# Gated cross-attention and quantised feed-forward block, pipelined over batch groups

A Trainium2 kernel in raw Bass, and a series of changes to it. Each change is traced through the code, then its result is given.

The kernel takes the batch in groups of `GT = 4` sequences and runs a three-stage pipeline: step n does attention and the first quantisation for group n (`front`), the hidden layer and its normalisation for group n - 1 (`mid`), and the second product for group n - 2 (`tail`). Steps 0, 1, NG and NG + 1 are written out, and a `Fori` loop covers the steps between. Step 0 also quantises and transposes the two weight matrices. Each engine issues its own queue inside one `nc.Block`, and most SBUF tiles have a single copy that every group reuses. Beyond the issue order of each queue, order between engines, and between instructions of one engine, comes from semaphores that count upwards over the whole run and are mostly waited for at counts computed from the group and tile index.

## The inputs

The reference program's inputs, by name, type and shape:

~~~text
x: float32 [16, 128, 256]
ctx_2048: float32 [16, 128, 256]
mask_BxS2_bk0: bool [16, 128]
g_xattn: float32 [1]
g_ffn: float32 [1]
L0_ffn_w1: float32 [1024, 256]
L0_ffn_b1: float32 [1024]
L0_ffn_ln_g: float32 [1024]
L0_ffn_ln_b: float32 [1024]
L0_ffn_w2: float32 [256, 1024]
L0_ffn_b2: float32 [256]
~~~

## The kernel

This version passes the check below.

~~~python
from contextlib import ExitStack
import concourse.bass as bass
from concourse import mybir
F32 = mybir.dt.float32
F16 = mybir.dt.float16
BF16 = mybir.dt.bfloat16
U8 = mybir.dt.uint8
ALU = mybir.AluOpType
ACT = mybir.ActivationFunctionType
AX = mybir.AxisListType
P = 128
GT = 4
PARTS = 3
ZB = 3
KB = 16
MAGIC = 1536.0
ROUND32 = 1.5 * 2.0 ** 23
EPS = 1e-5
CLIP = 1e-5
QMAX = 127.0
MASKED = 1e30
LOWEST = -1e28
def gated_xattn_ffn(nc, x, ctx, mask, g_x, g_f, w1, b1, ln_g, ln_b, w2, b2, out):
    B, S, D = x.shape
    F = w1.shape[0]
    assert S == P and ctx.shape[1] == P and B % GT == 0 and D == 2 * P and F % P == 0
    NG = B // GT
    DC = D // P
    FC = F // P
    HALF = F // 2
    SCALE = float(D) ** -0.5
    x_g = x.rearrange("(n t) s d -> n s t d", t=GT)
    ctx_g = ctx.rearrange("(n t) m d -> n m t d", t=GT)
    out_g = out.rearrange("(n h t) s d -> n h s t d", h=2, t=GT // 2)
    with ExitStack() as stack:
        def sb(name, shape, dt=F32):
            return stack.enter_context(nc.sbuf_tensor(name, shape, dt))
        def bank(name, shape, dt=F32):
            return stack.enter_context(nc.psum_tensor(name, shape, dt))
        def sem(name):
            return stack.enter_context(nc.semaphore(name))
        ident = sb("ident", [P, P])
        ident16 = sb("ident16", [P, P], F16)
        identb = sb("identb", [P, P], BF16)
        ones = sb("ones", [P, P])
        ones_row = sb("ones_row", [1, P], BF16)
        zero_g = sb("zero_g", [P, GT])
        eps_g = sb("eps_g", [P, GT])
        power_g = sb("power_g", [P, GT])
        scale_g = sb("scale_g", [P, GT])
        nscale_g = sb("nscale_g", [P, GT])
        over_f = sb("over_f", [P, GT])
        mask_u8 = sb("mask_u8", [1, B * P], U8)
        mask_row = sb("mask_row", [1, B * P], BF16)
        gates = sb("gates", [P, 2])
        tg = sb("tg", [P, 2])
        w1_in = sb("w1_in", [P, FC, D])
        w2_in = sb("w2_in", [P, DC, F])
        w1_q = sb("w1_q", [P, FC, D], BF16)
        w2_q = sb("w2_q", [P, DC, F], BF16)
        w1T = sb("w1T", [P, DC, F], BF16)
        w2T = sb("w2T", [P, FC, D], BF16)
        absum8 = sb("absum8", [P, 2, FC])
        absum = sb("absum", [P, 2])
        wmean = sb("wmean", [P, 2])
        winv = sb("winv", [P, 2])
        unit1 = sb("unit1", [P, 1])
        unit2 = sb("unit2", [P, 1])
        b1_in = sb("b1_in", [FC, P])
        b1_rest = sb("b1_rest", [FC, 2, P])
        b1_part = sb("b1_part", [FC, PARTS, P], BF16)
        round_c = sb("round_c", [P, 1])
        b1_rows = sb("b1_rows", [KB, F], BF16)
        lng = sb("lng", [P, F])
        lnb = sb("lnb", [P, F])
        b2_in = sb("b2_in", [P, D])
        b2g = sb("b2g", [P, D])
        x_in = sb("x_in", [P, GT, D])
        ctx_in = sb("ctx_in", [P, GT, D])
        x_st = sb("x_st", [P, GT, 6])
        x_mv = sb("x_mv", [P, GT, 2])
        x_c = sb("x_c", [P, GT, D])
        minus_g = sb("minus_g", [P, GT])
        x_nm = sb("x_nm", [P, GT])
        m_nm = sb("m_nm", [P, GT])
        ve = sb("ve", [P, GT])
        rstd = sb("rstd", [P, GT])
        rs = sb("rs", [P, GT])
        nrs = sb("nrs", [P, GT])
        xcT = sb("xcT", [P, GT, 4, P])
        smax = sb("smax", [P, GT])
        nbias = sb("nbias", [P, GT])
        probs = sb("probs", [P, GT, P])
        den = sb("den", [P, GT])
        den1 = sb("den1", [P, GT])
        rden = sb("rden", [P, GT])
        rgate = sb("rgate", [P, GT])
        probsT = sb("probsT", [P, GT, P])
        x1 = sb("x1", [P, GT, D])
        m_st = sb("m_st", [P, GT, 6])
        m_mv = sb("m_mv", [P, GT, 2])
        x1_c = sb("x1_c", [P, GT, D])
        amax1 = sb("amax1", [P, GT])
        ve1 = sb("ve1", [P, GT])
        rstd1 = sb("rstd1", [P, GT])
        rr1 = sb("rr1", [P, GT])
        ms1 = sb("ms1", [P, GT])
        ms1e = sb("ms1e", [P, GT])
        rrms1 = sb("rrms1", [P, GT])
        f1 = sb("f1", [P, GT])
        nm1 = sb("nm1", [P, GT])
        cl1 = sb("cl1", [P, GT])
        rc1 = sb("rc1", [P, GT])
        c1 = sb("c1", [P, GT])
        a1 = sb("a1", [P, GT])
        inv_a1 = sb("inv_a1", [P, GT])
        q1 = sb("q1", [P, GT, D], F16)
        qT = sb("qT", [P, GT, DC, P], BF16)
        r_part = sb("r_part", [P, GT, KB], BF16)
        r_rest1 = sb("r_rest1", [P, GT])
        r_rest2 = sb("r_rest2", [P, GT])
        rT = sb("rT", [KB, GT, P], BF16)
        h_s = sb("h_s", [P, GT, F])
        h_g = sb("h_g", [P, GT, F])
        h_y = sb("h_y", [P, GT, F])
        sum_h = sb("sum_h", [P, GT])
        nmu = sb("nmu", [P, GT])
        sum_v = sb("sum_v", [P, GT])
        ve_h = sb("ve_h", [P, GT])
        ve_h2 = sb("ve_h2", [P, GT])
        rstd_h = sb("rstd_h", [P, GT])
        sum_y = sb("sum_y", [P, GT])
        amax2 = sb("amax2", [P, GT])
        ms2 = sb("ms2", [P, GT])
        ms2e = sb("ms2e", [P, GT])
        rrms2 = sb("rrms2", [P, GT])
        nm2 = sb("nm2", [P, GT])
        cl2 = sb("cl2", [P, GT])
        rc2 = sb("rc2", [P, GT])
        c2 = sb("c2", [P, GT])
        a2 = sb("a2", [P, GT])
        q2 = sb("q2", [P, GT, F], F16)
        q2T = sb("q2T", [P, 2, FC, P], BF16)
        res = sb("res", [P, B, D])
        ps_z = bank("ps_z", [P, ZB, HALF])
        ps_q2 = bank("ps_q2", [P, FC, P], F16)
        ps_o = bank("ps_o", [P, 512])
        ps_f = bank("ps_f", [P, 3, 512])
        ps_s = ps_f[:, 2, :].rearrange("p (t m) -> p t m", t=GT)
        ps_pt = ps_f[:, 0, :].rearrange("p (t s) -> p t s", t=GT)
        ps_v = ps_f[:, 1:3, :].rearrange("p b (t d) -> p (b t) d", t=2)
        ps_q = ps_f[:, 0, :].bitcast(F16).rearrange("p (t c s) -> p t c s", t=GT, c=DC)
        ps_r = ps_f[:, 1, 0:GT * P // 2].bitcast(BF16).rearrange("p (t s) -> p t s", t=GT)
        ps_w = ps_z[:, 0:2, :].rearrange("p b f -> p (b f)").bitcast(BF16)
        ps_w2 = (ps_z[:, 2, :].bitcast(BF16), ps_q2[:, :, :].rearrange("p k s -> p (k s)").bitcast(BF16))
        ps_m = ps_o[:, 0:2]
        ld_small, ld_mask, ld_b1, ld_gates, ld_rows = (sem(s) for s in
            ("ld_small", "ld_mask", "ld_b1", "ld_gates", "ld_rows"))
        ld_w1, ld_w2, ld_x, ld_ctx = sem("ld_w1"), sem("ld_w2"), sem("ld_x"), sem("ld_ctx")
        s_const, s_ident = sem("s_const"), sem("s_ident")
        s_maskrow, s_b1 = sem("s_maskrow"), sem("s_b1")
        s_b1rows = sem("s_b1rows")
        s_wa, s_wsum, s_wmean, s_wr, s_wq = (sem(s) for s in ("s_wa", "s_wsum", "s_wmean", "s_wr", "s_wq"))
        s_wt, s_wT = sem("s_wt"), sem("s_wT")
        s_tanh, s_b2g = sem("s_tanh"), sem("s_b2g")
        gate_xs, gate_ms, gate_xc, gate_x1c = sem("gate_xs"), sem("gate_ms"), sem("gate_xc"), sem("gate_x1c")
        s_nmx, s_nm1 = sem("s_nmx"), sem("s_nm1")
        s_wabs2, s_wround, s_wunit, s_b1part = sem("s_wabs2"), sem("s_wround"), sem("s_wunit"), sem("s_b1part")
        s_xst, s_xmv, s_xc, s_ve, s_rstd, s_rs = (sem(s) for s in
            ("s_xst", "s_xmv", "s_xc", "s_ve", "s_rstd", "s_rs"))
        s_tp, s_xcT, s_sc, s_smax, s_nb, s_exp = (sem(s) for s in
            ("s_tp", "s_xcT", "s_sc", "s_smax", "s_nb", "s_exp"))
        s_pt, s_probsT, s_pv, s_den, s_x1 = (sem(s) for s in ("s_pt", "s_probsT", "s_pv", "s_den", "s_x1"))
        s_mst, s_mmv, s_x1c, s_amax1 = (sem(s) for s in ("s_mst", "s_mmv", "s_x1c", "s_amax1"))
        s_pool1, s_f1, s_k1, s_a1, s_inv = (sem(s) for s in ("s_pool1", "s_f1", "s_k1", "s_a1", "s_inv"))
        s_q1, s_q1t, s_qT, s_rp, s_rpart, s_rt, s_rT = (sem(s) for s in
            ("s_q1", "s_q1t", "s_qT", "s_rp", "s_rpart", "s_rt", "s_rT"))
        s_z, s_silu, s_res = sem("s_z"), sem("s_silu"), sem("s_res")
        s_gelu, s_nmu, s_sv, s_t, s_y, s_sy, s_amax2 = (sem(s) for s in
            ("s_gelu", "s_nmu", "s_sv", "s_t", "s_y", "s_sy", "s_amax2"))
        s_vh, s_rstdh, s_ms2, s_rrms2, s_k2, s_c2 = (sem(s) for s in
            ("s_vh", "s_rstdh", "s_ms2", "s_rrms2", "s_k2", "s_c2"))
        s_q2, s_q2t, s_q2T, s_o, s_out, st_out = (sem(s) for s in
            ("s_q2", "s_q2t", "s_q2T", "s_o", "s_out", "st_out"))
        block = stack.enter_context(nc.Block())
        def bcast(ap, n):
            return ap.unsqueeze(2).broadcast_to([P, GT, n])
        def schedule(eng, step):
            step(0, True, False, False)
            step(1, True, True, False)
            with eng.Fori(2, NG) as n:
                step(n, True, True, True)
            step(NG, False, True, True)
            step(NG + 1, False, False, True)
        def dyn(tile, at, size=1):
            return tile[:, at:at + size] if isinstance(at, int) else tile[:, bass.ds(at, size)]
        @block.sync
        def _(sp):
            def load(n):
                if not (isinstance(n, int) and n == 0):
                    sp.wait_ge(s_x1, n * GT)
                sp.dma_start(x_in[:, :, :], x_g[bass.ds(n, 1)].rearrange("o s t d -> (o s) t d")).then_inc(ld_x, 16)
                sp.dma_start(ctx_in[:, :, :], ctx_g[bass.ds(n, 1)].rearrange("o m t d -> (o m) t d")).then_inc(ld_ctx, 16)
            def store(n):
                for h in range(2):
                    sp.wait_ge(s_out, n * GT + 2 * h + 2)
                    sp.dma_start(out_g[bass.ds(n, 1), h].rearrange("o s t d -> (o s) t d"),
                                 dyn(res, n * GT + 2 * h, 2)).then_inc(st_out, 16)
            load(0)
            sp.dma_start(w1_in[:, :, :], w1.rearrange("(k p) d -> p k d", p=P)).then_inc(ld_w1, 16)
            sp.dma_start(w2_in[:, :, :], w2.rearrange("(k p) i -> p k i", p=P)).then_inc(ld_w2, 16)
            load(1)
            load(2)
            with sp.Fori(2, NG - 1) as n:
                store(n - 2)
                load(n + 1)
            for n in range(NG - 3, NG):
                store(n)
            sp.wait_ge(st_out, 16 * 2 * NG)
        @block.gpsimd
        def _(pool):
            pool.memset(ident[:, :], 0.0).then_inc(s_const, 1)
            pool.memset(ident16[:, :], 0.0).then_inc(s_const, 1)
            pool.memset(identb[:, :], 0.0).then_inc(s_const, 1)
            pool.wait_ge(s_const, 3)
            for m in (ident, ident16, identb):
                pool.affine_select(out=m[:, :], in_=m[:, :], compare_op=ALU.not_equal, fill=1.0, base=0,
                                   pattern=[[-1, P]], channel_multiplier=1).then_inc(s_ident, 1)
            pool.memset(ones[:, :], 1.0).then_inc(s_const, 1)
            pool.memset(ones_row[:, :], 1.0).then_inc(s_const, 1)
            for tile, value in ((zero_g, 0.0), (eps_g, EPS), (power_g, -0.5), (scale_g, SCALE),
                                (nscale_g, -SCALE), (over_f, 1.0 / F), (minus_g, -1.0)):
                pool.memset(tile[:, :], value).then_inc(s_const, 1)
            pool.memset(r_part[:, :, :], 0.0).then_inc(s_const, 1)
            pool.memset(b1_rows[:, :], 0.0).then_inc(s_const, 1)
            pool.wait_ge(s_const, 14)
            def masks():
                pool.wait_ge(ld_mask, 16)
                pool.tensor_scalar(mask_row[:, :], mask_u8[:, :], -1.0, MASKED, ALU.add, ALU.mult).then_inc(s_maskrow, 1)
            def bias_parts():
                pool.wait_ge(ld_b1, 16)
                pool.tensor_copy(b1_part[:, 0, :], b1_in[:, :]).then_inc(s_b1, 1)
                pool.wait_ge(s_b1, 1)
                pool.tensor_tensor(b1_rest[:, 0, :], b1_in[:, :], b1_part[:, 0, :], ALU.subtract).then_inc(s_b1, 1)
                pool.wait_ge(s_b1, 2)
                pool.tensor_copy(b1_part[:, 1, :], b1_rest[:, 0, :]).then_inc(s_b1, 1)
                pool.wait_ge(s_b1, 3)
                pool.tensor_tensor(b1_rest[:, 1, :], b1_rest[:, 0, :], b1_part[:, 1, :], ALU.subtract).then_inc(s_b1, 1)
                pool.wait_ge(s_b1, 4)
                pool.tensor_copy(b1_part[:, 2, :], b1_rest[:, 1, :]).then_inc(s_b1part, 1)
                pool.wait_ge(s_tanh, 1)
                pool.wait_ge(ld_small, 16 * 3)
                pool.tensor_scalar(b2g[:, :], b2_in[:, :], tg[:, 1:2], 0.0, ALU.mult, ALU.add).then_inc(s_b2g, 1)
            def centre_x(n):
                pool.wait_ge(s_xmv, n + 1)
                pool.tensor_tensor(x_nm[:, :], x_mv[:, :, 0], minus_g[:, :], ALU.mult).then_inc(s_nmx, 1)
                pool.wait_ge(s_nmx, n + 1).then_inc(gate_xc, 1)
                for t in range(GT):
                    pool.tensor_scalar(x_c[:, t, :], x_in[:, t, :], x_nm[:, t:t + 1], 1.0, ALU.add, ALU.mult)\
                        .then_inc(s_xc, 1)
            def powers_x(n):
                pool.wait_ge(s_xmv, n + 1)
                pool.tensor_tensor(ve[:, :], x_mv[:, :, 1], eps_g[:, :], ALU.add).then_inc(s_ve, 1)
                pool.wait_ge(s_ve, n + 1)
                pool.tensor_tensor(rstd[:, :], ve[:, :], power_g[:, :], ALU.pow).then_inc(s_rstd, 1)
                pool.wait_ge(s_rstd, n + 1)
                pool.tensor_tensor(rs[:, :], rstd[:, :], scale_g[:, :], ALU.mult)
                pool.tensor_tensor(nrs[:, :], rstd[:, :], nscale_g[:, :], ALU.mult).then_inc(s_rs, 1)
            def centre_x1(n):
                pool.wait_ge(s_mmv, n + 1)
                pool.tensor_tensor(m_nm[:, :], m_mv[:, :, 0], minus_g[:, :], ALU.mult).then_inc(s_nm1, 1)
                pool.wait_ge(s_nm1, n + 1).then_inc(gate_x1c, 1)
                for t in range(GT):
                    pool.tensor_scalar(x1_c[:, t, :], x1[:, t, :], m_nm[:, t:t + 1], 1.0, ALU.add, ALU.mult)\
                        .then_inc(s_x1c, 1)
            def powers_x1(n):
                steps = 6
                pool.wait_ge(s_mmv, n + 1)
                pool.tensor_tensor(ve1[:, :], m_mv[:, :, 1], eps_g[:, :], ALU.add).then_inc(s_pool1, 1)
                pool.wait_ge(s_pool1, n * steps + 1)
                pool.tensor_tensor(rstd1[:, :], ve1[:, :], power_g[:, :], ALU.pow).then_inc(s_pool1, 1)
                pool.wait_ge(s_pool1, n * steps + 2)
                pool.tensor_tensor(rr1[:, :], rstd1[:, :], rstd1[:, :], ALU.mult).then_inc(s_pool1, 1)
                pool.wait_ge(s_pool1, n * steps + 3)
                pool.tensor_tensor(ms1[:, :], rr1[:, :], m_mv[:, :, 1], ALU.mult).then_inc(s_pool1, 1)
                pool.wait_ge(s_pool1, n * steps + 4)
                pool.tensor_tensor(ms1e[:, :], ms1[:, :], eps_g[:, :], ALU.add).then_inc(s_pool1, 1)
                pool.wait_ge(s_pool1, n * steps + 5)
                pool.tensor_tensor(rrms1[:, :], ms1e[:, :], power_g[:, :], ALU.pow).then_inc(s_pool1, 1)
                pool.wait_ge(s_pool1, n * steps + 6)
                pool.tensor_tensor(f1[:, :], rrms1[:, :], rstd1[:, :], ALU.mult).then_inc(s_f1, 1)
            def inverse_parts(n):
                steps = 4
                pool.wait_ge(s_inv, n + 1)
                pool.tensor_tensor(r_part[:, :, 0:3], bcast(inv_a1[:, :], PARTS), bcast(zero_g[:, :], PARTS),
                                   ALU.add).then_inc(s_rp, 1)
                pool.wait_ge(s_rp, n * steps + 1)
                pool.tensor_tensor(r_rest1[:, :], inv_a1[:, :], r_part[:, :, 0], ALU.subtract).then_inc(s_rp, 1)
                pool.wait_ge(s_rp, n * steps + 2)
                pool.tensor_tensor(r_part[:, :, 3:6], bcast(r_rest1[:, :], PARTS), bcast(zero_g[:, :], PARTS),
                                   ALU.add).then_inc(s_rp, 1)
                pool.wait_ge(s_rp, n * steps + 3)
                pool.tensor_tensor(r_rest2[:, :], r_rest1[:, :], r_part[:, :, 3], ALU.subtract).then_inc(s_rp, 1)
                pool.wait_ge(s_rp, n * steps + 4)
                pool.tensor_tensor(r_part[:, :, 6:9], bcast(r_rest2[:, :], PARTS), bcast(zero_g[:, :], PARTS),
                                   ALU.add).then_inc(s_rpart, 1)
            def residual(n):
                for t in range(GT):
                    pool.tensor_tensor(dyn(res, n * GT + t), x1[:, t:t + 1, :], b2g[:, :].unsqueeze(1), ALU.add)\
                        .then_inc(s_res, 1)
            def powers_h(n):
                pool.wait_ge(s_sv, (n + 1) * GT)
                pool.tensor_tensor(ve_h[:, :], sum_v[:, :], over_f[:, :], ALU.mult).then_inc(s_vh, 1)
                pool.wait_ge(s_vh, n * 2 + 1)
                pool.tensor_tensor(ve_h2[:, :], ve_h[:, :], eps_g[:, :], ALU.add).then_inc(s_vh, 1)
                pool.wait_ge(s_vh, n * 2 + 2)
                pool.tensor_tensor(rstd_h[:, :], ve_h2[:, :], power_g[:, :], ALU.pow).then_inc(s_rstdh, 1)
            def powers_y(n):
                pool.wait_ge(s_sy, (n + 1) * GT)
                pool.tensor_tensor(ms2[:, :], sum_y[:, :], over_f[:, :], ALU.mult).then_inc(s_ms2, 1)
                pool.wait_ge(s_ms2, n * 2 + 1)
                pool.tensor_tensor(ms2e[:, :], ms2[:, :], eps_g[:, :], ALU.add).then_inc(s_ms2, 1)
                pool.wait_ge(s_ms2, n * 2 + 2)
                pool.tensor_tensor(rrms2[:, :], ms2e[:, :], power_g[:, :], ALU.pow).then_inc(s_rrms2, 1)
            def step(n, front, mid, tail):
                if front:
                    centre_x(n)
                    powers_x(n)
                if tail:
                    powers_y(n - 2)
                if isinstance(n, int) and n == 0:
                    masks()
                    bias_parts()
                if front:
                    centre_x1(n)
                    powers_x1(n)
                if mid:
                    powers_h(n - 1)
                if front:
                    inverse_parts(n)
                    residual(n)
            schedule(pool, step)
        @block.scalar
        def _(act):
            act.dma_start(gates[:, 0:1], g_x.rearrange("(a n) -> a n", a=1).partition_broadcast(P)).then_inc(ld_gates, 16)
            act.dma_start(gates[:, 1:2], g_f.rearrange("(a n) -> a n", a=1).partition_broadcast(P)).then_inc(ld_gates, 16)
            act.dma_start(mask_u8[:, :], mask.rearrange("b m -> (b m)").rearrange("(a n) -> a n", a=1)).then_inc(ld_mask, 16)
            act.dma_start(b1_in[:, :], b1.rearrange("(k p) -> k p", p=P)).then_inc(ld_b1, 16)
            act.dma_start(b2_in[:, :], b2.rearrange("(a n) -> a n", a=1).partition_broadcast(P)).then_inc(ld_small, 16)
            act.dma_start(lng[:, :], ln_g.rearrange("(a n) -> a n", a=1).partition_broadcast(P)).then_inc(ld_small, 16)
            act.dma_start(lnb[:, :], ln_b.rearrange("(a n) -> a n", a=1).partition_broadcast(P)).then_inc(ld_small, 16)
            act.wait_ge(ld_gates, 32)
            act.activation(tg[:, :], gates[:, :], ACT.Tanh).then_inc(s_tanh, 1)
            def abs_w2():
                act.wait_ge(ld_w2, 16)
                for i in range(4):
                    act.activation(h_s[:, i // 2, (i % 2) * HALF:(i % 2 + 1) * HALF],
                                   w2_in[:, i // 2, (i % 2) * HALF:(i % 2 + 1) * HALF],
                                   ACT.Abs, accum_out=absum8[:, 1, i:i + 1]).then_inc(s_wabs2, 1)
            def round_weights():
                act.wait_ge(s_wunit, 1)
                for i, w_in in enumerate((w1_in, w2_in)):
                    flat = w_in[:, :, :].rearrange("p a b -> p (a b)")
                    act.activation(flat, flat, ACT.Identity, scale=winv[:, i:i + 1], bias=round_c[:, 0:1])\
                       .then_inc(s_wround, 1)
            def bias_rows():
                act.wait_ge(s_b1part, 1)
                for i in range(PARTS):
                    for j in range(PARTS):
                        act.dma_start(b1_rows[PARTS * i + j:PARTS * i + j + 1, :].rearrange("o (k p) -> o k p", p=P),
                                      b1_part[:, j, :]).then_inc(ld_rows, 16)
            def copy_xc(n, t):
                act.wait_ge(s_tp, n * GT + t + 1)
                act.activation(xcT[:, t, :, :].rearrange("p a b -> p (a b)"), ps_f[:, t % 2, :], ACT.Copy)\
                   .then_inc(s_xcT, 1)
            def softmax(n):
                act.wait_ge(s_nb, n + 1)
                for t in range(GT):
                    act.activation(probs[:, t, :], ps_s[:, t, :], ACT.Exp, bias=nbias[:, t:t + 1],
                                   scale=rs[:, t:t + 1], accum_out=den[:, t:t + 1]).then_inc(s_exp, 1)
            def copy_probs(n):
                act.wait_ge(s_pt, n + 1)
                act.activation(probsT[:, :, :], ps_pt, ACT.Copy).then_inc(s_probsT, 1)
            def silu(n, t):
                for h in range(2):
                    i = 2 * t + h
                    act.wait_ge(s_z, n * GT * 2 + i + 1)
                    act.activation(h_s[:, t, h * HALF:(h + 1) * HALF], ps_z[:, i % ZB, :], ACT.Silu,
                                   scale=a1[:, t:t + 1]).then_inc(s_silu, 1)
            def gelu(n, t):
                act.wait_ge(s_silu, (n * GT + t + 1) * 2)
                act.activation(h_g[:, t, :], h_s[:, t, :], ACT.Gelu, accum_out=sum_h[:, t:t + 1]).then_inc(s_gelu, 1)
            def variance(n, t):
                act.wait_ge(s_nmu, n + 1)
                act.activation(h_s[:, t, :], h_g[:, t, :], ACT.Square, bias=nmu[:, t:t + 1],
                               accum_out=sum_v[:, t:t + 1]).then_inc(s_sv, 1)
            def square(n, t):
                act.wait_ge(s_y, n * GT + t + 1)
                act.activation(h_g[:, t, :], h_y[:, t, :], ACT.Square, accum_out=sum_y[:, t:t + 1]).then_inc(s_sy, 1)
            def step(n, front, mid, tail):
                first = isinstance(n, int) and n == 0
                if tail:
                    for t in range(GT):
                        square(n - 2, t)
                for t in range(GT):
                    if front:
                        copy_xc(n, t)
                    if mid:
                        silu(n - 1, t)
                if first:
                    abs_w2()
                if front:
                    softmax(n)
                    copy_probs(n)
                if first:
                    round_weights()
                    bias_rows()
                if mid:
                    for t in range(GT):
                        gelu(n - 1, t)
                    for t in range(GT):
                        variance(n - 1, t)
            schedule(act, step)
        @block.tensor
        def _(pe):
            def weight_sums():
                pe.wait_ge(s_wsum, 1)
                pe.matmul(ps_m, ones[:, :], absum[:, :], start=True, stop=True).then_inc(s_wmean, 1)
            def turn_weights():
                pe.wait_ge(s_wq, 1)
                for k in range(FC):
                    for c in range(DC):
                        last = pe.transpose(ps_w[:, c * F + k * P:c * F + (k + 1) * P], w1_q[:, k, c * P:(c + 1) * P],
                                            identb[:, :])
                last.then_inc(s_wt, 1)
                pe.wait_ge(s_wq, 2)
                for k in range(FC):
                    for c in range(DC):
                        at = (k * DC + c) * P
                        last = pe.transpose(ps_w2[at // F][:, at % F:at % F + P], w2_q[:, c, k * P:(k + 1) * P],
                                            identb[:, :])
                last.then_inc(s_wt, 1)
            def turn(n, t):
                if t == 0:
                    pe.wait_ge(ld_ctx, 16 * (n + 1))
                    if not (isinstance(n, int) and n == 0):
                        pe.wait_ge(s_qT, n)
                        pe.wait_ge(s_rT, n)
                pe.wait_ge(s_xc, n * GT + t + 1)
                if t >= 2:
                    pe.wait_ge(s_xcT, n * GT + t - 1)
                for c in range(DC):
                    pe.transpose(ps_f[:, t % 2, c * P:(c + 1) * P], x_c[:, t, c * P:(c + 1) * P], ident[:, :])
                for c in range(DC):
                    last = pe.transpose(ps_f[:, t % 2, (2 + c) * P:(3 + c) * P], ctx_in[:, t, c * P:(c + 1) * P],
                                        ident[:, :])
                last.then_inc(s_tp, 1)
            def scores(n, t):
                pe.wait_ge(s_xcT, n * GT + t + 1)
                pe.matmul(ps_s[:, t, :], xcT[:, t, 0, :], xcT[:, t, 2, :], start=True, stop=False)
                pe.matmul(ps_s[:, t, :], xcT[:, t, 1, :], xcT[:, t, 3, :], start=False, stop=False)
                pe.matmul(ps_s[:, t, :], ones_row[:, :], dyn(mask_row, (n * GT + t) * P, P), start=False, stop=True)\
                  .then_inc(s_sc, 1)
            def turn_probs(n):
                for t in range(GT):
                    pe.wait_ge(s_exp, n * GT + t + 1)
                    last = pe.transpose(ps_pt[:, t, :], probs[:, t, :], ident[:, :])
                last.then_inc(s_pt, 1)
            def read_out(n):
                pe.wait_ge(s_probsT, n + 1)
                for t in range(GT):
                    pe.matmul(ps_v[:, t, :], probsT[:, t, :], ctx_in[:, t, :], start=True, stop=True).then_inc(s_pv, 1)
            def quantised(n):
                for t in range(GT):
                    pe.wait_ge(s_q1, n * GT + t + 1)
                    for c in range(DC):
                        last = pe.transpose(ps_q[:, t, c, :], q1[:, t, c * P:(c + 1) * P], ident16[:, :])
                last.then_inc(s_q1t, 1)
                pe.wait_ge(s_rpart, n + 1)
                for t in range(GT):
                    last = pe.transpose(ps_r[0:KB, t, :], r_part[:, t, :], identb[:, :])
                last.then_inc(s_rt, 1)
            def hidden(n, t):
                if t == 0:
                    pe.wait_ge(s_qT, n + 1)
                    pe.wait_ge(s_rT, n + 1)
                for h in range(2):
                    i = 2 * t + h
                    if i >= ZB:
                        pe.wait_ge(s_silu, n * GT * 2 + i - ZB + 1)
                    elif not (isinstance(n, int) and n == 0):
                        pe.wait_ge(s_silu, n * GT * 2)
                    z = ps_z[:, i % ZB, :]
                    for c in range(DC):
                        pe.matmul(z, qT[:, t, c, :], w1T[:, c, h * HALF:(h + 1) * HALF], start=(c == 0), stop=False)
                    pe.matmul(z, rT[:, t, :], b1_rows[:, h * HALF:(h + 1) * HALF], start=False, stop=True)\
                      .then_inc(s_z, 1)
            def turn_q2(n, t):
                pe.wait_ge(s_q2, n * GT + t + 1)
                if t:
                    pe.wait_ge(s_q2T, n * GT + t)
                for k in range(FC):
                    last = pe.transpose(ps_q2[:, k, :], q2[:, t, k * P:(k + 1) * P], ident16[:, :])
                last.then_inc(s_q2t, 1)
            def result(n, t):
                pe.wait_ge(s_q2T, n * GT + t + 1)
                if t:
                    pe.wait_ge(s_out, n * GT + t)
                for k in range(FC):
                    last = pe.matmul(ps_o[:, 0:D], q2T[:, t % 2, k, :], w2T[:, k, :], start=(k == 0), stop=(k == FC - 1))
                last.then_inc(s_o, 1)
            def step(n, front, mid, tail):
                first = isinstance(n, int) and n == 0
                for t in range(GT):
                    if mid:
                        hidden(n - 1, t)
                    if front:
                        turn(n, t)
                        if first and t == 0:
                            pe.wait_ge(s_maskrow, 1)
                        if t:
                            scores(n, t - 1)
                if front:
                    scores(n, GT - 1)
                if first:
                    weight_sums()
                if tail:
                    turn_q2(n - 2, 0)
                    turn_q2(n - 2, 1)
                    result(n - 2, 0)
                if front:
                    turn_probs(n)
                if tail:
                    turn_q2(n - 2, 2)
                    result(n - 2, 1)
                if front:
                    read_out(n)
                if tail:
                    turn_q2(n - 2, 3)
                    result(n - 2, 2)
                    result(n - 2, 3)
                if first:
                    turn_weights()
                if front:
                    quantised(n)
                if first:
                    pe.wait_ge(ld_rows, 16 * PARTS * PARTS)
                    pe.wait_ge(s_wT, 3)
            pe.wait_ge(s_const, 14)
            pe.wait_ge(s_ident, 3)
            schedule(pe, step)
        @block.vector
        def _(dve):
            def x_stats(n):
                dve.wait_ge(ld_x, 16 * (n + 1))
                for t in range(GT):
                    last = dve.bn_stats(x_st[:, t, :], x_in[:, t, :])
                last.then_inc(s_xst, 1)
                dve.wait_ge(s_xst, n + 1).then_inc(gate_xs, 1)
                for t in range(GT):
                    last = dve.bn_aggr(x_mv[:, t, :], x_st[:, t, :])
                last.then_inc(s_xmv, 1)
            def row_max(n):
                dve.wait_ge(s_sc, (n + 1) * GT)
                dve.tensor_reduce(smax[:, :], ps_s, AX.X, ALU.max).then_inc(s_smax, 1)
                dve.wait_ge(s_rs, n + 1)
                dve.wait_ge(s_smax, n + 1)
                dve.scalar_tensor_tensor(out=nbias[:, :], in0=smax[:, :], scalar=LOWEST, in1=nrs[:, :],
                                         op0=ALU.max, op1=ALU.mult).then_inc(s_nb, 1)
            def gate(n):
                dve.wait_ge(s_exp, (n + 1) * GT)
                dve.tensor_scalar(den1[:, :], den[:, :], 0.5, None, ALU.max).then_inc(s_den, 1)
                dve.wait_ge(s_den, n * 3 + 1)
                dve.reciprocal(rden[:, :], den1[:, :]).then_inc(s_den, 1)
                dve.wait_ge(s_den, n * 3 + 2)
                dve.tensor_scalar(rgate[:, :], rden[:, :], tg[:, 0:1], None, ALU.mult).then_inc(s_den, 1)
            def attended(n):
                dve.wait_ge(s_den, n * 3 + 3)
                if not (isinstance(n, int) and n == 0):
                    dve.wait_ge(s_res, n * GT)
                for t in range(GT):
                    dve.wait_ge(s_pv, n * GT + 2 * (t // 2) + 2)
                    dve.scalar_tensor_tensor(out=x1[:, t, :], in0=ps_v[:, t, :], scalar=rgate[:, t:t + 1],
                                             in1=x_in[:, t, :], op0=ALU.mult, op1=ALU.add).then_inc(s_x1, 1)
                dve.wait_ge(s_x1, (n + 1) * GT)
                for t in range(GT):
                    last = dve.bn_stats(m_st[:, t, :], x1[:, t, :])
                last.then_inc(s_mst, 1)
                dve.wait_ge(s_mst, n + 1).then_inc(gate_ms, 1)
                for t in range(GT):
                    last = dve.bn_aggr(m_mv[:, t, :], m_st[:, t, :])
                last.then_inc(s_mmv, 1)
            def row_max1(n):
                dve.wait_ge(s_x1c, (n + 1) * GT)
                dve.tensor_reduce(amax1[:, :], x1_c[:, :, :], AX.X, ALU.max, apply_absolute_value=True).then_inc(s_amax1, 1)
            def scales1(n):
                dve.wait_ge(s_f1, n + 1)
                dve.wait_ge(s_amax1, n + 1)
                dve.tensor_tensor(nm1[:, :], amax1[:, :], f1[:, :], ALU.mult).then_inc(s_k1, 1)
                dve.wait_ge(s_k1, n * 3 + 1)
                dve.tensor_scalar(cl1[:, :], nm1[:, :], CLIP, None, ALU.max).then_inc(s_k1, 1)
                dve.wait_ge(s_k1, n * 3 + 2)
                dve.reciprocal(rc1[:, :], cl1[:, :]).then_inc(s_k1, 1)
                if not (isinstance(n, int) and n == 0):
                    dve.wait_ge(s_silu, n * GT * 2)
                else:
                    dve.wait_ge(s_wunit, 1)
                dve.tensor_scalar(a1[:, :], cl1[:, :], unit1[:, 0:1], None, ALU.mult).then_inc(s_a1, 1)
                dve.wait_ge(s_k1, n * 3 + 3)
                dve.scalar_tensor_tensor(out=c1[:, :], in0=rc1[:, :], scalar=QMAX, in1=f1[:, :],
                                         op0=ALU.mult, op1=ALU.mult).then_inc(s_a1, 1)
                dve.wait_ge(s_a1, n * 2 + 1)
                dve.reciprocal(inv_a1[:, :], a1[:, :]).then_inc(s_inv, 1)
            def quantise1(n):
                dve.wait_ge(s_a1, n * 2 + 2)
                for t in range(GT):
                    dve.tensor_scalar(q1[:, t, :], x1_c[:, t, :], c1[:, t:t + 1], MAGIC, ALU.mult, ALU.add).then_inc(s_q1, 1)
            def copy1(n):
                dve.wait_ge(s_q1t, n + 1)
                dve.tensor_scalar(qT[:, :, :, :].rearrange("p t c s -> p (t c s)"),
                                  ps_q.rearrange("p t c s -> p (t c s)"), MAGIC, None, ALU.subtract)\
                   .then_inc(s_qT, 1)
                dve.wait_ge(s_rt, n + 1)
                dve.tensor_copy(rT[:, :, :], ps_r[0:KB, :, :]).then_inc(s_rT, 1)
            def mean(n):
                dve.wait_ge(s_gelu, (n + 1) * GT)
                dve.tensor_scalar(nmu[:, :], sum_h[:, :], -1.0 / F, None, ALU.mult).then_inc(s_nmu, 1)
            def norm(n, t):
                dve.wait_ge(s_nmu, n + 1)
                dve.scalar_tensor_tensor(out=h_y[:, t, :], in0=h_g[:, t, :], scalar=nmu[:, t:t + 1], in1=lng[:, :],
                                         op0=ALU.add, op1=ALU.mult).then_inc(s_t, 1)
            def norm2(n, t):
                dve.wait_ge(s_rstdh, n + 1)
                dve.wait_ge(s_t, n * GT + t + 1)
                dve.scalar_tensor_tensor(out=h_y[:, t, :], in0=h_y[:, t, :], scalar=rstd_h[:, t:t + 1], in1=lnb[:, :],
                                         op0=ALU.mult, op1=ALU.add).then_inc(s_y, 1)
            def row_max2(n, t):
                dve.wait_ge(s_y, n * GT + t + 1)
                dve.tensor_reduce(amax2[:, t:t + 1], h_y[:, t, :], AX.X, ALU.max, apply_absolute_value=True)\
                   .then_inc(s_amax2, 1)
            def scales2(n):
                dve.wait_ge(s_rrms2, n + 1)
                dve.wait_ge(s_amax2, (n + 1) * GT)
                dve.tensor_tensor(nm2[:, :], amax2[:, :], rrms2[:, :], ALU.mult).then_inc(s_k2, 1)
                dve.wait_ge(s_k2, n * 3 + 1)
                dve.tensor_scalar(cl2[:, :], nm2[:, :], CLIP, None, ALU.max).then_inc(s_k2, 1)
                dve.wait_ge(s_k2, n * 3 + 2)
                dve.reciprocal(rc2[:, :], cl2[:, :]).then_inc(s_k2, 1)
                dve.tensor_scalar(a2[:, :], cl2[:, :], unit2[:, 0:1], None, ALU.mult).then_inc(s_c2, 1)
                dve.wait_ge(s_k2, n * 3 + 3)
                dve.scalar_tensor_tensor(out=c2[:, :], in0=rc2[:, :], scalar=QMAX, in1=rrms2[:, :],
                                         op0=ALU.mult, op1=ALU.mult).then_inc(s_c2, 1)
            def quantise2(n, t):
                dve.wait_ge(s_c2, n * 2 + 2)
                dve.tensor_scalar(q2[:, t, :], h_y[:, t, :], c2[:, t:t + 1], MAGIC, ALU.mult, ALU.add).then_inc(s_q2, 1)
            def copy2(n, t):
                dve.wait_ge(s_q2t, n * GT + t + 1)
                if t >= 2:
                    dve.wait_ge(s_o, n * GT + t - 1)
                dve.tensor_scalar(q2T[:, t % 2, :, :].rearrange("p k s -> p (k s)"),
                                  ps_q2[:, :, :].rearrange("p k s -> p (k s)"), MAGIC, None, ALU.subtract)\
                   .then_inc(s_q2T, 1)
            def finish(n, t):
                dve.wait_ge(s_o, n * GT + t + 1)
                dve.wait_ge(s_res, n * GT + t + 1)
                at = dyn(res, n * GT + t)
                dve.scalar_tensor_tensor(out=at, in0=ps_o[:, 0:D].unsqueeze(1), scalar=a2[:, t:t + 1],
                                         in1=at, op0=ALU.mult, op1=ALU.add).then_inc(s_out, 1)
            def abs_w1():
                dve.wait_ge(ld_w1, 16)
                dve.tensor_reduce(absum8[:, 0, :], w1_in[:, :, :], AX.X, ALU.add, apply_absolute_value=True).then_inc(s_wa, 1)
            def weight_scales():
                dve.wait_ge(s_wabs2, 4)
                dve.wait_ge(s_wa, 1)
                dve.tensor_reduce(absum[:, 0:1], absum8[:, 0, :], AX.X, ALU.add)
                dve.tensor_reduce(absum[:, 1:2], absum8[:, 1, 0:4], AX.X, ALU.add).then_inc(s_wsum, 1)
                dve.wait_ge(s_wmean, 1)
                dve.tensor_scalar(wmean[:, :], ps_m, 1.0 / (F * D), CLIP, ALU.mult, ALU.max).then_inc(s_wa, 1)
                dve.wait_ge(s_wa, 2)
                dve.tensor_scalar(unit1[:, :], wmean[:, 0:1], 1.0 / QMAX, None, ALU.mult)
                dve.wait_ge(s_tanh, 1)
                dve.tensor_scalar(unit2[:, :], wmean[:, 1:2], 1.0 / QMAX, tg[:, 1:2], ALU.mult, ALU.mult)
                dve.reciprocal(winv[:, :], wmean[:, :]).then_inc(s_wunit, 1)
            def clip_weights(i):
                dve.wait_ge(s_wround, i + 1)
                w_in, w_q = ((w1_in, w1_q), (w2_in, w2_q))[i]
                dve.tensor_scalar(w_q[:, :, :].rearrange("p a b -> p (a b)"), w_in[:, :, :].rearrange("p a b -> p (a b)"),
                                  ROUND32, 1.0, ALU.subtract, ALU.min).then_inc(s_wq, 1)
            def copy_weights():
                dve.wait_ge(s_wt, 1)
                dve.tensor_scalar(w1T[:, :, :].rearrange("p a b -> p (a b)"), ps_w, -1.0, None, ALU.max).then_inc(s_wT, 1)
                dve.wait_ge(s_wt, 2)
                w2T_flat = w2T[:, :, :].rearrange("p a b -> p (a b)")
                for i in range(2):
                    dve.tensor_scalar(w2T_flat[:, i * F:(i + 1) * F], ps_w2[i], -1.0, None, ALU.max).then_inc(s_wT, 1)
            def step(n, front, mid, tail):
                m, k = n - 1, n - 2
                first = isinstance(n, int) and n == 0
                if front:
                    x_stats(n)
                if first:
                    dve.memset(round_c[:, :], ROUND32)
                    abs_w1()
                if tail:
                    for t in range(GT):
                        row_max2(k, t)
                    scales2(k)
                    for t in range(GT):
                        quantise2(k, t)
                if front:
                    row_max(n)
                if tail:
                    copy2(k, 0)
                    copy2(k, 1)
                    finish(k, 0)
                if first:
                    weight_scales()
                if front:
                    gate(n)
                if tail:
                    copy2(k, 2)
                    finish(k, 1)
                if front:
                    attended(n)
                if tail:
                    copy2(k, 3)
                    finish(k, 2)
                if first:
                    clip_weights(0)
                    clip_weights(1)
                if mid:
                    if isinstance(n, int) and n == 1:
                        dve.wait_ge(ld_small, 16 * 3)
                    mean(m)
                    norm(m, 0)
                    norm(m, 1)
                if tail:
                    finish(k, 3)
                if front:
                    row_max1(n)
                if mid:
                    norm(m, 2)
                if front:
                    scales1(n)
                    quantise1(n)
                if first:
                    copy_weights()
                if mid:
                    norm(m, 3)
                    norm2(m, 0)
                if front:
                    copy1(n)
                if mid:
                    norm2(m, 1)
                    norm2(m, 2)
                    norm2(m, 3)
            schedule(dve, step)
_INS = ['x', 'ctx_2048', 'mask_BxS2_bk0', 'g_xattn', 'g_ffn', 'L0_ffn_w1', 'L0_ffn_b1', 'L0_ffn_ln_g', 'L0_ffn_ln_b',
        'L0_ffn_w2', 'L0_ffn_b2']
def kernel(**inputs):
    import numpy as _np
    import concourse.bacc as _bacc
    from concourse import mybir as _mybir
    from concourse.bass_utils import run_bass_kernel_spmd as _run
    nc = _bacc.Bacc("TRN2", target_bir_lowering=False, num_devices=1)
    arrays, args = {}, []
    for name in _INS:
        a = _np.ascontiguousarray(inputs[name])
        arrays[f"in_{name}_dram"] = a
        args.append(nc.dram_tensor(f"in_{name}_dram", a.shape, _mybir.dt.from_np(a.dtype), kind="ExternalInput").ap())
    shape = inputs['x'].shape
    args.append(nc.dram_tensor("out_0_dram", shape, _mybir.dt.float32, kind="ExternalOutput").ap())
    gated_xattn_ffn(nc, *args)
    r = _run(nc, [arrays], core_ids=[0])
    return r.results[0]["out_0_dram"]
~~~

## The check

Each version is built for the chip and then run in the instruction-level simulator with its race detector on. The run must end, and the outputs must be finite and agree with the reference within bounds. A version can fail by a data race (a PSUM bank conflict among them), a semaphore race, a deadlock, NaN or inf, wrong values, a read of memory that it has not written, or a refusal by the build. The simulator fills memory that was never written with NaN and refuses most reads of bytes that still belong to an earlier tile.

## Change 1, to the kernel above

~~~diff
--- before.py
+++ after.py
@@ -420,6 +420,8 @@
                         gelu(n - 1, t)
                     for t in range(GT):
                         variance(n - 1, t)
+                    for t in range(GT):
+                        square(n - 1, t)
             schedule(act, step)
         @block.tensor
         def _(pe):
@@ -520,6 +522,9 @@
                             pe.wait_ge(s_maskrow, 1)
                         if t:
                             scores(n, t - 1)
+                    if tail:
+                        turn_q2(n - 2, t)
+                        result(n - 2, t)
                 if front:
                     scores(n, GT - 1)
                 if first:
~~~

The change adds square(n - 1, t) after variance on the scalar engine and turn_q2(n - 2, t) with result(n - 2, t) inside the tensor loop, leaving the existing calls in place. Two things are to be checked: whether s_sy, s_q2t and s_o advance once per tile, and whether the s_q2T wait of result(n - 2, 0) can be met before scores(n, 3) is issued.

`s_sy` gets four counts per group from the squares after `variance(n - 1, t)` and four more at the head of the next step; `s_q2t` and `s_o` also have two calls per tile. None advances once per tile. In step 1 `square(0, 0)` writes tile 0 of `h_g`, and step 2 opens with `square(0, 0)` again. Its wait is `s_y` at 1, reached before the first one ran. The squares of tiles 1 to 3 in between wait for `s_y` alone, and the scalar queue never waits for `s_sy`. The second write of `h_g` is not ordered behind the first.

In step 2 `result(0, 0)` waits for `s_q2T` at 1, from `copy2(0, 0)`. That stands behind `row_max(2)`, which waits for `s_sc` at 12 and so for `scores(2, 3)`, issued after the loop that holds `result(0, 0)`. This circle is a second fault and stops a chip too. The race is met first, because the repeated square finds its wait met and runs, while a deadlock shows only once everything is parked.

Verdict: it fails with a data race.

Result: the version failed with a data race.

~~~text
RaceCondition: Single-core race (core 0)
WRITE(h_g) without proper synchronization with prior op WRITE(h_g) which is Activation instruction #58, but this WRITE is only synchronized with Activation instructions through #57.
Prior Instruction I-481 : ACT Activation wait:S[s_y]>=1 out=[dt.float32@h_g_set:[[4096, 128], [1, 1024]], dt.float32@sum_y_set:[[4, 128], [1, 1]]] in=[dt.float32@h_y_set:[[4096, 128], [1, 1024]], 0, 1, 0] func=ActivationFunctionType.Square  update:S[s_sy]++1
Current Instruction I-500 : ACT Activation wait:S[s_y]>=R[Activation_tmp_497] out=[dt.float32@h_g_set:[[4096, 128], [1, 1024]], dt.float32@sum_y_set:[[4, 128], [1, 1]]] in=[dt.float32@h_y_set:[[4096, 128], [1, 1024]], 0, 1, 0] func=ActivationFunctionType.Square  update:S[s_sy]++1
~~~

## Change 2, to the kernel above

~~~diff
--- before.py
+++ after.py
@@ -325,19 +325,20 @@
             def step(n, front, mid, tail):
                 if front:
                     centre_x(n)
-                    powers_x(n)
                 if tail:
                     powers_y(n - 2)
+                if front:
+                    powers_x(n)
                 if isinstance(n, int) and n == 0:
                     masks()
                     bias_parts()
                 if front:
                     centre_x1(n)
                     powers_x1(n)
+                    inverse_parts(n)
                 if mid:
                     powers_h(n - 1)
                 if front:
-                    inverse_parts(n)
                     residual(n)
             schedule(pool, step)
         @block.scalar
@@ -398,21 +399,26 @@
                 act.wait_ge(s_y, n * GT + t + 1)
                 act.activation(h_g[:, t, :], h_y[:, t, :], ACT.Square, accum_out=sum_y[:, t:t + 1]).then_inc(s_sy, 1)
             def step(n, front, mid, tail):
-                first = isinstance(n, int) and n == 0
-                if tail:
-                    for t in range(GT):
-                        square(n - 2, t)
-                for t in range(GT):
-                    if front:
-                        copy_xc(n, t)
-                    if mid:
-                        silu(n - 1, t)
-                if first:
+                if mid:
+                    silu(n - 1, 0)
+                    silu(n - 1, 1)
+                if front:
+                    copy_xc(n, 0)
+                if mid:
+                    silu(n - 1, 2)
+                if front:
+                    copy_xc(n, 1)
+                if mid:
+                    silu(n - 1, 3)
+                if front:
+                    copy_xc(n, 2)
+                    copy_xc(n, 3)
+                if isinstance(n, int) and n == 0:
                     abs_w2()
                 if front:
                     softmax(n)
                     copy_probs(n)
-                if first:
+                if isinstance(n, int) and n == 0:
                     round_weights()
                     bias_rows()
                 if mid:
@@ -420,6 +426,8 @@
                         gelu(n - 1, t)
                     for t in range(GT):
                         variance(n - 1, t)
+                    for t in range(GT):
+                        square(n - 1, t)
             schedule(act, step)
         @block.tensor
         def _(pe):
@@ -520,6 +528,9 @@
                             pe.wait_ge(s_maskrow, 1)
                         if t:
                             scores(n, t - 1)
+                    if tail:
+                        turn_q2(n - 2, t)
+                        result(n - 2, t)
                 if front:
                     scores(n, GT - 1)
                 if first:
@@ -702,29 +713,27 @@
                     dve.memset(round_c[:, :], ROUND32)
                     abs_w1()
                 if tail:
-                    for t in range(GT):
-                        row_max2(k, t)
                     scales2(k)
-                    for t in range(GT):
-                        quantise2(k, t)
+                    quantise2(k, 0)
+                    quantise2(k, 1)
+                    copy2(k, 0)
+                    quantise2(k, 2)
+                    copy2(k, 1)
+                    finish(k, 0)
+                    quantise2(k, 3)
+                    copy2(k, 2)
+                    finish(k, 1)
+                    copy2(k, 3)
+                    finish(k, 2)
                 if front:
                     row_max(n)
                 if tail:
-                    copy2(k, 0)
-                    copy2(k, 1)
-                    finish(k, 0)
+                    finish(k, 3)
                 if first:
                     weight_scales()
                 if front:
                     gate(n)
-                if tail:
-                    copy2(k, 2)
-                    finish(k, 1)
-                if front:
                     attended(n)
-                if tail:
-                    copy2(k, 3)
-                    finish(k, 2)
                 if first:
                     clip_weights(0)
                     clip_weights(1)
@@ -734,8 +743,6 @@
                     mean(m)
                     norm(m, 0)
                     norm(m, 1)
-                if tail:
-                    finish(k, 3)
                 if front:
                     row_max1(n)
                 if mid:
@@ -751,9 +758,13 @@
                 if front:
                     copy1(n)
                 if mid:
+                    row_max2(m, 0)
                     norm2(m, 1)
+                    row_max2(m, 1)
                     norm2(m, 2)
+                    row_max2(m, 2)
                     norm2(m, 3)
+                    row_max2(m, 3)
             schedule(dve, step)
 _INS = ['x', 'ctx_2048', 'mask_BxS2_bk0', 'g_xattn', 'g_ffn', 'L0_ffn_w1', 'L0_ffn_b1', 'L0_ffn_ln_g', 'L0_ffn_ln_b',
         'L0_ffn_w2', 'L0_ffn_b2']
~~~

The change reorders the Pool, scalar and vector steps, moves square and row_max2 one step earlier, and adds turn_q2 and result calls to the tensor loop beside the existing ones. Two things are to be checked: whether powers_y(n - 2) has read sum_y before square(n - 1, t) writes it, and whether s_q2t and s_o advance once per tile as copy2 and finish count them.

`square(n - 1, t)` writes `sum_y` after `s_y` from `norm2(m, t)`, which waits for `s_rstdh` at n from `powers_h(n - 1)`. Earlier in that Pool step, `powers_y(n - 2)` waits for `s_ms2` of the multiply that reads `sum_y`. The read is complete before the square.

`turn_q2(n - 2, t)` and `result(n - 2, t)` stand in the loop and again after it, so `s_q2t` and `s_o` advance by 8 per group where `copy2` and `finish` count 4. In step 2 the loop's results bring `s_o` to 4. After `scores(2, 3)` come `turn_q2(0, 0)`, `turn_q2(0, 1)` and a second `result(0, 0)`; their `s_q2` and `s_q2T` counts are already met, and `result` waits for `s_out` only `if t:`. Meanwhile `finish(0, 3)`, behind `row_max(2)`, passes `s_o` at 4 and reads `ps_o[:, 0:D]`. Nothing orders that read against the new matmuls into the same bank; where the two meet in time, the Trainium skill ("PSUM — Partial Sum Buffer") makes it a collision on the chip.

Verdict: it fails with a data race.

Result: the version failed with a data race.

~~~text
PsumBankConflict: PSUM bank conflict (core 0): DVE READ(ps_o) and the earlier PE WRITE(ps_o) both use PSUM bank 4, partitions 0-31, and nothing orders them: the earlier instruction is PE instruction #288 and engine DVE is only synchronized with PE instructions through #269. Two engines may not access one 2048-byte PSUM bank within the same 32-partition quadrant at the same time, reads included and whether or not their bytes overlap (here partitions 0-127 on PE and 0-127 on DVE): the bank is one single-ported RAM per partition and the hardware does not arbitrate. On trn2 the NEFF runs to completion and NRT reports TRAINIUM_NC_ERROR_TYPE_PSUM_COLLISION (NRT_EXEC_COMPLETED_WITH_ERR, code 1004), a colliding read can return corrupted data and a colliding Activation or DVE write is mostly dropped; measured for every pairing of a PE write, an Activation read or write and a DVE read or write in one block, clean across quadrants and across banks. Order the two with a semaphore wait, or put them on different banks. (neuron-cc's scheduler fences such pairs, in a pass concourse does not run; Tile serializes the accesses to each PSUM bank.)
[cut]
~~~

## Change 3, to the kernel above

~~~diff
--- before.py
+++ after.py
@@ -734,8 +734,6 @@
                     mean(m)
                     norm(m, 0)
                     norm(m, 1)
-                if tail:
-                    finish(k, 3)
                 if front:
                     row_max1(n)
                 if mid:
@@ -751,9 +749,13 @@
                 if front:
                     copy1(n)
                 if mid:
+                    row_max2(m, 0)
                     norm2(m, 1)
+                    row_max2(m, 1)
                     norm2(m, 2)
+                    row_max2(m, 2)
                     norm2(m, 3)
+                    row_max2(m, 3)
             schedule(dve, step)
 _INS = ['x', 'ctx_2048', 'mask_BxS2_bk0', 'g_xattn', 'g_ffn', 'L0_ffn_w1', 'L0_ffn_b1', 'L0_ffn_ln_g', 'L0_ffn_ln_b',
         'L0_ffn_w2', 'L0_ffn_b2']
~~~

The change takes the finish(k, 3) call out of the vector step and adds row_max2(m, t) calls around the norm2(m, t) calls, leaving the row_max2(k, t) loop in place. Two things are to be checked: whether amax2 holds all four of group k's maxima when scales2(k) passes its s_amax2 wait, and whether s_out and res still receive all four tiles of each group.

In step 1 the new calls run `row_max2(0, 0)` to `row_max2(0, 3)` and bring `s_amax2` to 4. Step 2 runs the old loop over the same tiles and writes `amax2` a second time. `scales2(0)` then waits for `s_amax2` at 4, a count reached in step 1, and its multiply reads all four columns. Its other wait, `s_rrms2`, comes from Pool, which in step 2 has seen the vector queue only up to `s_xmv`, ahead of the repeated maxima. No wait covers those writes, so the read of `amax2` races with them. `h_y` is unchanged between the two rounds, so a chip would read the same maxima; here only the detector's rule is broken.

`finish(k, 3)` is issued nowhere, so `s_out` gains 3 per group and the fourth tile of `res` lacks its product. After step 2 `s_out` stands at 3. With four groups or more, the second half of `store(0)` waits for 4, `load(3)` is queued behind it, and `x_stats(3)` opens step 3 with a wait for that load, ahead of `finish(1, 0)`, which would give the fourth count. This deadlock is real on a chip, but lies one step behind the race.

Verdict: it fails with a data race.

Result: the version failed with a data race.

~~~text
RaceCondition: Single-core race (core 0)
READ(amax2) without proper synchronization with prior op WRITE(amax2) which is DVE instruction #111, but this READ is only synchronized with DVE instructions through #110.
Prior Instruction I-1523 : DVE TensorReduce wait:S[s_y]>=R[DVE_tmp_1520] out=[dt.float32@amax2_set:[[4, 128], [1, 1]]] in=[dt.float32@h_y_set:[[4096, 128], [1, 1024]]] op=AluOpType.max axis=AxisListType.X apply_absolute_value=True  update:S[s_amax2]++1
Current Instruction I-1542 : DVE TensorTensor wait:S[s_amax2]>=R[DVE_tmp_1539] out=[dt.float32@nm2_set:[[4, 128], [1, 4]]] in=[dt.float32@amax2_set:[[4, 128], [1, 4]], dt.float32@rrms2_set:[[4, 128], [1, 4]]] op=AluOpType.mult  update:S[s_k2]++1
~~~
